# A change to a kernel

A Trainium2 kernel in raw Bass. Each change is traced through the code before it is run; then its result is given, and at the end why.

## The inputs

From the reference program:

~~~python
kernel_name = 'mk_flamingo_gated_d2_seqx_r8_6f0e6f'
~~~

The reference program's inputs, by name, type and shape:

~~~text
x: float32 [16, 128, 256]
ctx_2048: float32 [16, 128, 256]
mask_Bx1x2048_fk1: float32 [16, 1, 256]
g_xattn: float32 [2]
g_ffn: float32 [2]
L0_xattn_Wq: float32 [128, 128]
L0_xattn_bq: float32 [128]
L0_xattn_Wk: float32 [128, 128]
L0_xattn_bk: float32 [128]
L0_xattn_Wv: float32 [128, 128]
L0_xattn_bv: float32 [128]
L0_ffn_router_weight: float32 [8, 256]
L0_ffn_gate_up_proj: float32 [8, 352, 256]
L0_ffn_down_proj: float32 [8, 256, 176]
L0_ffn_sh_gate_w: float32 [704, 256]
L0_ffn_sh_up_w: float32 [704, 256]
L0_ffn_sh_down_w: float32 [256, 704]
L0_ffn_shared_gate_w: float32 [1, 256]
L1_xattn_Wq: float32 [256, 2048]
L1_xattn_Wk: float32 [256, 512]
L1_xattn_Wv: float32 [256, 512]
L1_xattn_Wo: float32 [2048, 256]
L1_xattn_q_norm_w: float32 [128]
L1_xattn_k_norm_w: float32 [128]
L1_ffn_w_gate: float32 [1024, 256]
L1_ffn_w_up: float32 [1024, 256]
L1_ffn_w_down: float32 [256, 1024]
~~~

## The kernel

This version passes the check below. Parts that the changes do not touch are left out, as marked.

~~~python
from contextlib import ExitStack
import numpy as np
import concourse.bass as bass
from concourse import mybir
F32 = mybir.dt.float32
F32R = mybir.dt.float32r
BF16 = mybir.dt.bfloat16
ALU = mybir.AluOpType
ACT = mybir.ActivationFunctionType
AX = mybir.AxisListType
B, S, D = 16, 128, 256
P = 128
# ... lines 13 to 20 left out
ROUND = 12582912.0
class Batch:
    def __init__(self, number, half, parity):
        self.number, self.half, self.parity = number, half, parity
    def plus(self, n):
        parity = self.parity + n
        return Batch(self.number + n, self.half + parity // 2, parity % 2)
def fixed(n):
    return Batch(n, n // 2, n % 2)
def wait(engine, semaphore, value):
    if isinstance(value, int) and value <= 0:
        return
    engine.wait_ge(semaphore, value)
def paired_loop(engine, first, last, step):
    with engine.Fori(first // 2, last // 2) as half:
        for parity in range(2):
            step(Batch(half * 2 + parity, half, parity))
def attention0(nc, ctx_mem, shared, x, ctx, mask, wq, wk, wv, bq, bk, bv, consts):
    xres, ident, gates = shared["x"], shared["ident"], shared["gates"]
    def sb(name, shape, dt=F32):
        return ctx_mem.enter_context(nc.sbuf_tensor(name, shape, dt))
# ... lines 42 to 57 left out
    xn = sb("a_xn", [P, D])
# ... lines 59 to 88 left out
    with nc.Block() as block:
        @block.sync
        def _(sp):
# ... lines 92 to 131 left out
            def step(b):
                load(b.plus(2))
                distribute(b.plus(1))
            for n in range(2):
                step(fixed(n))
            paired_loop(sp, 2, B - 2, step)
            distribute(fixed(B - 1))
        @block.tensor
        def _(pe):
            def project_qk(b):
# ... lines 142 to 145 left out
                nc.tensor.matmul(misc[:, 0:D], w_sb[:, 0, :], xn[:], start=True, stop=True)
# ... lines 147 to 211 left out
            def step(b, one=True, two=True):
                done = 0
                for tile, halves in zip(range(1, 7), (0, 3, 3, 3, 3, 4)):
                    turn = [halves // 3, halves // 3, halves - halves // 3 * 2] if one else [0] * 3
                    pass2(b, tile)
                    if two and tile == 1:
                        project_qk(b.plus(2))
                    if not one and tile == 5:
                        wait(pe, s["bit_sums"], 4)
                        nc.tensor.matmul(misc[:, 0:3], ones[:], bit_sum[:], start=True, stop=True).then_inc(s["bit_mean"], 1)
                    if one and tile == 2:
                        project_v(b.plus(1), int(two))
                    for part in range(3):
                        for _ in range(turn[part]):
                            pass1(b.plus(1), done)
                            done += 1
                        if part < 2:
                            weigh(b, tile - 1, part)
                pass2(b, 7)
                for k in range(2):
                    weigh(b, 6, k)
                    if one and k == 0:
                        transpose_max(b.plus(1), int(two))
                if one:
                    pass2(b.plus(1), 0)
                for k in range(2):
                    weigh(b, 7, k)
            for n in range(2):
                step(fixed(n))
            paired_loop(pe, 2, B - 2, step)
# ... lines 242 to 244 left out
        def _(dve):
# ... lines 246 to 264 left out
            def normalise(b):
                wait(dve, s["qk_psum"], b.number)
                nc.vector.tensor_scalar(xn[:], xres[:, b.number, :], mv[:, b.number, 0:1],
                                        rstd[:, bass.ds(b.number, 1)],
                                        ALU.subtract, ALU.mult).then_inc(s["xn_ready"], 1)
            def full_qk(b):
                wait(dve, s["qk_psum"], b.number + 1)
                wait(dve, s["split_done"], 2 * b.number)
                for i in range(2):
                    nc.vector.scalar_tensor_tensor(full[i][:], misc[:, i * D:(i + 1) * D], bias[:, i:i + 1],
                                                   maskb[:, b.number, :], ALU.add, ALU.mult).then_inc(s["full_done"], 1)
# ... lines 276 to 292 left out
            def value_bias(b):
                wait(dve, s["v_psum"], b.number + 1)
                wait(dve, s["vst_ready"], 4 * b.number)
                nc.vector.tensor_tensor(vt[:], misc[:, 0:D].rearrange("p (c n) -> p c n", c=2),
                                        bv_row[:].unsqueeze(1).broadcast_to([P, 2, P]), ALU.add).then_inc(s["vt_ready"], 1)
# ... lines 298 to 309 left out
            def finish(b):
# ... lines 311 to 316 left out
                nc.vector.tensor_tensor(xres[:, b.number, :], xres[:, b.number, :], tmp[:], ALU.add).then_inc(s["fin_done"], 1)
# ... lines 318 to 334 left out
            def step(b, one=True, two=True, before=True):
                def reduce(first, last):
                    if one:
                        for half in range(first, last):
                            reduce_max(b.plus(1), half)
                if two:
                    normalise(b.plus(2))
                if one:
                    stack_k(b.plus(1))
                if two:
                    full_qk(b.plus(2))
                    split_qk(b.plus(2))
                reduce(0, 3)
                if one:
                    value_bias(b.plus(1))
                reduce(3, 6)
                if before:
                    inverse(b.plus(-1))
                reduce(6, 9)
                if before:
                    finish(b.plus(-1))
                reduce(9, 16)
            step(fixed(0), before=False)
            step(fixed(1))
            paired_loop(dve, 2, B - 2, step)
# ... lines 360 to 363 left out
            for i in range(3):
                nc.vector.tensor_reduce(bit_sum[:, i:i + 1], bit_f[:, i, :], AX.X, ALU.add,
# ... lines 366 to 375 left out
            for i in range(3):
                dve.wait_ge(s["bit_chain"], i + 3)
                nc.vector.tensor_scalar(bit_f[:, i, :], bit_f[:, i, :], -1.0, ROUND,
                                        ALU.max, ALU.add).then_inc(s["bit_chain"], 1)
            for i in range(3):
                dve.wait_ge(s["bit_chain"], i + 6)
                nc.vector.tensor_scalar(shared["bit_w"][i][:], bit_f[:, i, :], ROUND, None, ALU.subtract)
# ... lines 383 to 385 left out
        def _(act):
# ... lines 387 to 395 left out
            def shift(b):
                wait(act, s["mt_ready"], b.number + 1)
                nc.scalar.activation(qst[b.parity][96:96 + HEADS0, :, :],
                                     misc[0:HEADS0, 0:D].unsqueeze(1).broadcast_to([HEADS0, GROUPS, D]),
# ... lines 400 to 421 left out
            def step(b, one=True, before=True):
                for tile in range(8):
                    exps(b, tile)
                    if before and tile == 0:
                        evacuate(b.plus(-1))
                    if one and tile == 0:
                        stack_q(b.plus(1))
                if one:
                    shift(b.plus(1))
            step(fixed(0), before=False)
            step(fixed(1))
            paired_loop(act, 2, B - 2, step)
# ... lines 434 to 437 left out
        def _(pool):
            def settle():
                pool.nop(nofuse=True)
            def mask_rows(b):
# ... lines 442 to 445 left out
                settle()
                for g in range(GROUPS):
                    nc.gpsimd.tensor_scalar(krep[96:128, g, :], mrow[b.parity][96:128, :],
                                            cst[96:128, C_KA:C_KA + 1], cst[96:128, C_KB + g:C_KB + g + 1],
                                            ALU.mult, ALU.add).then_inc(s["q3_krep"], 1)
                wait(pool, s["q_stacked"], b.number)
                wait(pool, s["q3_krep"], 4 * (b.number + 1))
                settle()
                nc.gpsimd.tensor_scalar(qrep[96:128, :, :],
                                        mrow[b.parity][96:128, :].unsqueeze(1).broadcast_to([32, GROUPS, D]),
                                        cst[96:128, C_QA:C_QA + 1], cst[96:128, C_QB:C_QB + 1],
                                        ALU.mult, ALU.add).then_inc(s["q3_qrep"], 1)
            def stack_k(b):
# ... lines 459 to 461 left out
                settle()
# ... lines 463 to 465 left out
            def place_v(b):
# ... lines 467 to 470 left out
                settle()
                for c in range(2):
                    for half in range(2):
                        first = vst[b.parity][:, c, 8 * half:8 * half + 8, :]
                        flat = first.rearrange("p h n -> p (h n)")
                        out = bass.AP(flat.tensor, flat.offset + 64 * half, [list(flat.ap[0]), [P + 8, 8], [1, 8]])
# ... lines 477 to 496 left out
            def step(b):
                stack_k(b.plus(1))
                place_v(b.plus(1))
                mask_rows(b.plus(2))
            for n in range(2):
                step(fixed(n))
            paired_loop(pool, 2, B - 2, step)
            stack_k(fixed(B - 1))
            place_v(fixed(B - 1))
TILES, GROUPS_OF_TILES = 4, 4
TOK = TILES * S
EXPERTS = 8
# ... lines 509 to 511 left out
def mixture(nc, mem, shared, weights, router, select, rank):
    xres, ident, gates, stats = shared["x"], shared["ident"], shared["gates"], shared["stats"]
    def sb(name, shape, dt=F32):
        return mem.enter_context(nc.sbuf_tensor("m_" + name, shape, dt))
# ... lines 516 to 527 left out
    xn = sb("xn", [P, TILES, D])
# ... lines 529 to 550 left out
    names = """in0 stage0 stage1 stage2 stage3 eps_done aggr sqrt_done rstd_done sel_done hi_w lo_w
# ... lines 552 to 556 left out
    with nc.Block() as block:
# ... lines 558 to 566 left out
        def _(pe):
            def transpose_x(n, kc):
# ... lines 569 to 574 left out
                for t in range(TILES):
                    last = nc.tensor.transpose(misc[:, t * S:(t + 1) * S], xn[:, t, kc * P:(kc + 1) * P], ident[:])
# ... lines 577 to 583 left out
            def transpose_logits(n):
                wait(pe, s["logit_read"], n + 1)
                pe.nop(nofuse=True)
# ... lines 587 to 676 left out
        def _(dve):
            def normalise(n):
                wait(dve, s["tr_ready"], 2 * n)
                for t in range(TILES):
                    b = TILES * n + t
                    nc.vector.tensor_scalar(xn[:, t, :], xres[:, b, :], mv[:, b, 0:1], rstd[:, bass.ds(b, 1)],
# ... lines 683 to 693 left out
            def route_a(n):
# ... lines 695 to 698 left out
                chain(nc.vector.tensor_tensor(e[:, :, 0:EXPERTS], logits[:, :, 0:EXPERTS],
                                              r1[:].unsqueeze(2).broadcast_to([P, TILES, EXPERTS]), ALU.subtract), base + 2)
                chain(nc.vector.tensor_scalar(e[:, :, EXPERTS:], logits[:, :, EXPERTS:EXPERTS + 1], -1.0, None, ALU.mult), base + 3)
            def pick(base, src, w):
                wide = [P, TILES, EXPERTS]
                chain(nc.vector.tensor_reduce(r1[:], src, AX.X, ALU.max), base + 1)
                chain(nc.vector.tensor_tensor(w[:], src, r1[:].unsqueeze(2).broadcast_to(wide), ALU.is_equal), base + 2)
                chain(nc.vector.tensor_tensor(w[:], w[:], rank_sb[:], ALU.mult), base + 3)
                chain(nc.vector.tensor_reduce(r1[:], w[:], AX.X, ALU.max), base + 4)
                chain(nc.vector.tensor_tensor(w[:], w[:], r1[:].unsqueeze(2).broadcast_to(wide), ALU.is_equal), base + 5)
            def route_b(n):
# ... lines 710 to 714 left out
                ins = nc.vector.scalar_tensor_tensor(w2[:], w1[:], -4.0, probs, ALU.mult, ALU.add)
                chain(ins, base + 9)
                wide = [P, TILES, EXPERTS]
                chain(nc.vector.tensor_reduce(r1[:], w2[:], AX.X, ALU.max), base + 10)
                chain(nc.vector.tensor_tensor(w2[:], w2[:], r1[:].unsqueeze(2).broadcast_to(wide), ALU.is_equal), base + 11)
                chain(nc.vector.tensor_tensor(w2[:], w2[:], rank_sb[:], ALU.mult), base + 12)
                chain(nc.vector.tensor_reduce(r1[:], w2[:], AX.X, ALU.max), base + 13)
                chain(nc.vector.tensor_tensor(w2[:], w2[:], r1[:].unsqueeze(2).broadcast_to(wide), ALU.is_equal), base + 14)
                chain(nc.vector.tensor_tensor(w1[:], w1[:], w2[:], ALU.add), base + 15)
# ... lines 724 to 727 left out
            def route_c(n):
                base = COMB * n
                wide = [P, TILES, EXPERTS]
                probs = e[:, :, 0:EXPERTS]
                chain2(nc.vector.tensor_tensor(w1[:], w1[:], probs, ALU.mult), base + 1)
                chain2(nc.vector.tensor_reduce(r1[:], w1[:], AX.X, ALU.add), base + 2)
                chain2(nc.vector.reciprocal(r1[:], r1[:]), base + 3)
                chain2(nc.vector.tensor_tensor(comb_f[:, :, 0:EXPERTS], w1[:],
                                               r1[:].unsqueeze(2).broadcast_to(wide), ALU.mult), base + 4)
                chain2(nc.vector.tensor_scalar(e[:, :, EXPERTS:], e[:, :, EXPERTS:], 1.0, None, ALU.add), base + 5)
# ... lines 738 to 761 left out
            def add_y(n, half):
                wait(dve, s["y_ready"], 2 * n + half + 1)
                tiles = xres[:, bass.ds(TILES * n + 2 * half, 2), :].rearrange("p t d -> p (t d)")
                nc.vector.scalar_tensor_tensor(tiles, misc[:], gates[:, 2:3], tiles, ALU.mult,
                                               ALU.add).then_inc(s["y_read"], 1)
# ... lines 767 to 795 left out
            last.then_inc(s["aggr"], 1)
            dve.wait_ge(s["in0"], 48)
            nc.vector.tensor_copy(select_r[:], select_f[:]).then_inc(s["sel_done"], 1)
            dve.wait_ge(s["sqrt_done"], 1)
# ... lines 800 to 816 left out
        def _(act):
# ... lines 818 to 870 left out
            act.wait_ge(s["aggr"], 1)
            act.wait_ge(s["eps_done"], 1)
            nc.scalar.activation(rstd[:], mv[:, :, 1], ACT.Sqrt, bias=eps[:, 0:1]).then_inc(s["sqrt_done"], 1)
# ... lines 874 to 886 left out
KV, HPK = 4, 4
# ... lines 888 to 890 left out
def attention1(nc, mem, shared, weights, norm_w, ctx):
    xres, ident, gates, stats = shared["x"], shared["ident"], shared["gates"], shared["stats"]
    def sb(name, shape, dt=F32):
        return mem.enter_context(nc.sbuf_tensor("c_" + name, shape, dt))
# ... lines 895 to 904 left out
    half_neg = sb("half_neg", [P, KV])
    cbuf = [sb(f"ctx{i}", [P, D]) for i in range(2)]
    xn = sb("xn", [P, D])
# ... lines 908 to 912 left out
    rms = sb("rms", [P, 5 * KV])
# ... lines 914 to 930 left out
    names = """in0 stage0 stage1 hi_w lo_w eps_done aggr sqrt_done rstd_done wqk_done ctx_in0 ctx_in1 xn_done
        x_tr x_hi x_lo pj_ready sq_done ssq_done ms_done rms_done mul_done v_read kt_tr kt_read qt_tr qt_read
# ... lines 933 to 937 left out
    def spread(ap):
        return ap.unsqueeze(2).broadcast_to([P, 4, 128])
    with nc.Block() as block:
        @block.sync
        def _(sp):
            def step(b):
                wait(sp, s["x_tr"], b.number - 1)
                sp.dma_start(cbuf[b.parity][:], ctx[b.number]).then_inc(s[f"ctx_in{b.parity}"], 16)
# ... lines 946 to 952 left out
            paired_loop(sp, 2, B, step)
        @block.tensor
        def _(pe):
            def transpose_in(b):
# ... lines 957 to 960 left out
                for src, at in ((xn, 0), (cbuf[b.parity], 2)):
# ... lines 962 to 965 left out
            def project(a, c):
# ... lines 967 to 974 left out
                for kc in range(2):
                    row = kc + (2 if c < 2 else 0)
# ... lines 977 to 981 left out
                    nc.tensor.matmul(pj[c % 2][:], in_hi[:, row, :], wh, start=kc == 0, stop=False)
                    nc.tensor.matmul(pj[c % 2][:], in_hi[:, row, :], wl, start=False, stop=False)
                    last = nc.tensor.matmul(pj[c % 2][:], in_lo[:, row, :], wh, start=False, stop=kc == 1)
# ... lines 985 to 1096 left out
            paired_loop(pe, 2, B - 2, step)
# ... lines 1098 to 1100 left out
        def _(dve):
            def normalise(b):
                wait(dve, s["x_tr"], b.number)
                nc.vector.tensor_scalar(xn[:], xres[:, b.number, :], mv[:, b.number, 0:1], rstd[:, bass.ds(b.number, 1)],
# ... lines 1105 to 1110 left out
            def sum_squares(a, k):
                wait(dve, s["sq_done"], 5 * a.number + k + 1)
                nc.vector.tensor_reduce(ssq[:, 4 * k:4 * k + 4], heads(sq[k % 2][:]),
                                        AX.X, ALU.add).then_inc(s["ssq_done"], 1)
            def scale(a, k):
                wait(dve, s["rms_done"], 5 * a.number + k + 1)
# ... lines 1117 to 1123 left out
                nc.vector.tensor_tensor(heads(dst[:]), heads(pj[bank][:]), spread(rms[:, 4 * k:4 * k + 4]),
# ... lines 1125 to 1137 left out
            def total(b, i):
                wait(dve, s["exp_done"], 4 * b.number + i + 1)
                nc.vector.tensor_reduce(tot[:, 4 * i:4 * i + 4], heads(probs[i][:]), AX.X, ALU.add).then_inc(s["sum_done"], 1)
# ... lines 1141 to 1146 left out
            def add_out(b):
                wait(dve, s["out_ready"], 4 * b.number + 4)
                nc.vector.scalar_tensor_tensor(xres[:, b.number, :], out[:, 0:D], gates[:, 1:2], xres[:, b.number, :],
                                               ALU.mult, ALU.add).then_inc(s["x_done"], 1)
                wait(dve, s["x_done"], b.number + 1)
                nc.vector.bn_stats(stats[:, b.number, :], xres[:, b.number, :])
            def step(b, do_b=True, do_a=True, do_x=True):
                a = b.plus(1)
                if do_a:
                    sum_squares(a, 0)
                if do_b:
                    shift(b, 0)
                if do_a:
                    scale(a, 0)
                if do_b:
                    total(b, 0)
                    shift(b, 1)
                if do_a:
                    evacuate_k(a)
                    sum_squares(a, 1)
                if do_b:
                    total(b, 1)
                    shift(b, 2)
                if do_a:
                    scale(a, 1)
                    sum_squares(a, 2)
                if do_b:
                    total(b, 2)
                    split_out(b, 0)
                if do_a:
                    scale(a, 2)
                    sum_squares(a, 3)
                if do_b:
                    shift(b, 3)
                    split_out(b, 1)
                    total(b, 3)
                if do_a:
                    scale(a, 3)
                    sum_squares(a, 4)
                if do_b:
                    split_out(b, 2)
                if do_x:
                    normalise(b.plus(2))
                if do_a:
                    scale(a, 4)
                if do_x:
                    split_in(b.plus(2))
                if do_b:
                    split_out(b, 3)
                    add_out(b)
            nc.vector.memset(eps[:], LN_EPS).then_inc(s["eps_done"], 1)
            nc.vector.memset(half_neg[:], -0.5).then_inc(s["eps_done"], 1)
            for b in range(B):
                last = nc.vector.bn_aggr(mv[:, b, :], stats[:, b, :])
            last.then_inc(s["aggr"], 1)
# ... lines 1202 to 1204 left out
            dve.wait_ge(s["sqrt_done"], 1)
# ... lines 1206 to 1216 left out
            paired_loop(dve, 2, B - 2, step)
# ... lines 1218 to 1220 left out
        def _(act):
# ... lines 1222 to 1251 left out
            def step(b, do_b=True, do_a=True, do_x=True):
                a = b.plus(1)
                if do_a:
                    square(a, 0)
                if do_b:
                    exp(b, 0)
                if do_a:
                    values(a)
                if do_b:
                    exp(b, 1)
                if do_a:
                    square(a, 1)
                if do_b:
                    evacuate_p(b, 0)
                if do_a:
                    square(a, 2)
                if do_b:
                    exp(b, 2)
                    evacuate_p(b, 1)
                    split_out(b, 0)
                if do_a:
                    evacuate_q(a, 0)
                    square(a, 3)
                if do_b:
                    exp(b, 3)
                    split_out(b, 1)
                    evacuate_p(b, 2)
                if do_a:
                    evacuate_q(a, 1)
                    square(a, 4)
                if do_b:
                    split_out(b, 2)
                    evacuate_p(b, 3)
                if do_a:
                    evacuate_q(a, 2)
                if do_x:
                    split_in(b.plus(2))
                if do_b:
                    split_out(b, 3)
                if do_a:
                    evacuate_q(a, 3)
            act.wait_ge(s["aggr"], 1)
            act.wait_ge(s["eps_done"], 1)
            nc.scalar.activation(rstd[:], mv[:, :, 1], ACT.Sqrt, bias=eps[:, 0:1]).then_inc(s["sqrt_done"], 1)
            step(fixed(-2), do_b=False, do_a=False)
            for j in range(PIECES):
                wait(act, s[f"stage{j % 2}"], 16 * (j // 2 + 1))
                copy(w_hi[:, j, :], stage[j % 2][:]).then_inc(s["hi_w"], 1)
            step(fixed(-1), do_b=False)
            for n in range(2):
                step(fixed(n))
            paired_loop(act, 2, B - 2, step)
            step(fixed(B - 2), do_x=False)
            step(fixed(B - 1), do_a=False, do_x=False)
        @block.gpsimd
        def _(pool):
            def settle():
                pool.nop(nofuse=True)
            def root(a, k):
                n = 5 * a.number + k
                cols = slice(4 * k, 4 * k + 4)
                wait(pool, s["ssq_done"], n + 1)
                settle()
                nc.gpsimd.tensor_scalar(ms[:, cols], ssq[:, cols], 1.0 / HD1, RMS_EPS, ALU.mult, ALU.add).then_inc(s["ms_done"], 1)
                wait(pool, s["ms_done"], n + 1)
                settle()
                nc.gpsimd.tensor_tensor(rms[:, cols], ms[:, cols], half_neg[:], ALU.pow).then_inc(s["rms_done"], 1)
            def norm(b, i):
                wait(pool, s["inv_done"], 4 * b.number + i + 1)
                settle()
                nc.gpsimd.tensor_tensor(heads(probs[i][:]), heads(probs[i][:]), spread(inv[:, 4 * i:4 * i + 4]),
                                        ALU.mult).then_inc(s["norm_done"], 1)
            def step(b, do_b=True, do_a=True):
                for i in range(4):
                    if do_a:
                        root(b.plus(1), i)
                    if do_b:
                        norm(b, i)
                if do_a:
                    root(b.plus(1), 4)
            pool.wait_ge(s["eps_done"], 2)
            step(fixed(-1), do_b=False)
            for n in range(2):
                step(fixed(n))
            paired_loop(pool, 2, B - 2, step)
            step(fixed(B - 2))
            step(fixed(B - 1), do_a=False)
HCH = FF // P
def bitlinear(nc, mem, shared, out):
    xres, gates, stats = shared["x"], shared["gates"], shared["stats"]
    ident_f = shared["ident"]
    def sb(name, shape, dt=F32):
        return mem.enter_context(nc.sbuf_tensor("d_" + name, shape, dt))
    def ps(name, cols, dt=F32):
        return mem.enter_context(nc.psum_tensor("d_" + name, [P, cols], dt))
    wq = shared["bit_w"]
    wmean = shared["bit_mean"]
# ... lines 1349 to 1354 stand in the diff
    xn = sb("xn", [P, B, D])
    amax = sb("amax", [P, B])
    qs = sb("qs", [P, B])
    unit = sb("unit", [P, B])
    gate_a = sb("gate_a", [P, B])
    up_a = sb("up_a", [P, B])
    down_a = sb("down_a", [P, B])
    xq = sb("xq", [P, B, D], BF16)
    xq_t = [sb(f"xq_t{i}", [P, 2, P], BF16) for i in range(2)]
    sg = [sb(f"sg{i}", [P, FF]) for i in range(2)]
    h = [sb(f"h{i}", [P, FF]) for i in range(2)]
    hs = sb("hs", [P, FF])
    sq = sb("sq", [P, FF])
    ssq = sb("ssq", [P, 2])
    hms = sb("hms", [P, 2])
    hr = sb("hr", [P, 2])
    hmax = sb("hmax", [P, B])
    hunit = sb("hunit", [P, B])
    hqs = sb("hqs", [P, B])
    hq = [sb(f"hq{i}", [P, FF], BF16) for i in range(2)]
    hq_t = [sb(f"hq_t{i}", [P, FF], BF16) for i in range(2)]
    g_ps = ps("g", FF)
    u_ps = ps("u", FF)
# ... lines 1378 to 1384 stand in the diff
    with nc.Block() as block:
        @block.sync
        def _(sp):
            def store(b):
                wait(sp, s["x_done"], b.number + 1)
                sp.dma_start(out[b.number], xres[:, b.number, :]).then_inc(s["stored"], 16)
            for n in range(2):
                store(fixed(n))
            paired_loop(sp, 2, B, store)
            sp.wait_ge(s["stored"], 16 * B)
# ... lines 1395 to 1400 stand in the diff
                last.then_inc(s["xt_ready"], 1)
            def gate_up(b):
                wait(pe, s["xt_read"], b.number + 1)
                for i, (bank, free, ready) in enumerate(((g_ps, "silu_done", "g_ready"), (u_ps, "h_done", "u_ready"))):
                    wait(pe, s[free], b.number)
                    for half in range(2):
                        for kc in range(2):
                            last = nc.tensor.matmul(bank[:, half * 512:(half + 1) * 512], xq_t[b.parity][:, kc, :],
                                                    wq[i][:, kc * FF + half * 512:kc * FF + (half + 1) * 512],
                                                    start=kc == 0, stop=kc == 1)
                    last.then_inc(s[ready], 1)
            def transpose_h(b):
                wait(pe, s["hq_done"], b.number + 1)
                wait(pe, s["ht_read"], b.number)
                for c in range(HCH):
                    last = nc.tensor.transpose(h_tr[:, c * P:(c + 1) * P], hq[b.parity][:, c * P:(c + 1) * P], ident[:])
                last.then_inc(s["ht_ready"], 1)
            def down(b):
                wait(pe, s["ht_read"], b.number + 1)
                wait(pe, s["x_done"], b.number)
                for c in range(HCH):
                    last = nc.tensor.matmul(y_ps[:, 0:D], hq_t[b.parity][:, c * P:(c + 1) * P], wq[2][:, c * D:(c + 1) * D],
                                            start=c == 0, stop=c == HCH - 1)
                last.then_inc(s["y_ready"], 1)
            def step(b, one=True, two=True, behind=2):
                if one:
                    gate_up(b.plus(1))
                if two:
                    transpose_x(b.plus(2))
                if behind > 1:
# ... lines 1431 to 1438 stand in the diff
            for n in range(2):
                step(fixed(n), behind=n)
            paired_loop(pe, 2, B - 2, step)
            step(fixed(B - 2), two=False)
            step(fixed(B - 1), one=False, two=False)
            down(fixed(B - 2))
            transpose_h(fixed(B - 1))
            down(fixed(B - 1))
        @block.vector
        def _(dve):
# ... lines 1449 to 1454 stand in the diff
            last.then_inc(s["aggr"], 1)
            dve.wait_ge(s["sqrt_done"], 1)
            nc.vector.reciprocal(rstd[:], rstd[:]).then_inc(s["x_chain"], 1)
            dve.wait_ge(s["x_chain"], 1)
            for b in range(B):
                last = nc.vector.tensor_scalar(xn[:, b, :], xres[:, b, :], mv[:, b, 0:1], rstd[:, b:b + 1],
                                               ALU.subtract, ALU.mult)
            nc.vector.tensor_tensor(rms[:], rstd[:], rstd[:], ALU.mult).then_inc(s["x_chain"], 1)
            dve.wait_ge(s["x_chain"], 2)
            nc.vector.tensor_tensor(rms[:], rms[:], mv[:, :, 1], ALU.mult).then_inc(s["x_chain"], 1)
            dve.wait_ge(s["x_chain"], 3)
            nc.vector.tensor_scalar(rms[:], rms[:], RMS_EPS, None, ALU.add).then_inc(s["x_chain"], 1)
            nc.vector.tensor_reduce(amax[:], xn[:], AX.X, ALU.max, apply_absolute_value=True).then_inc(s["x_chain"], 1)
            dve.wait_ge(s["rms_done"], 1)
            dve.wait_ge(s["x_chain"], 5)
            nc.vector.tensor_tensor(amax[:], amax[:], rms[:], ALU.mult).then_inc(s["x_chain"], 1)
            dve.wait_ge(s["x_chain"], 6)
# ... lines 1472 to 1477 stand in the diff
            def product(b):
                wait(dve, s["silu_done"], b.number + 1)
                wait(dve, s["u_ready"], b.number + 1)
                wait(dve, s["sq_done"], b.number - 1)
                nc.vector.scalar_tensor_tensor(h[b.parity][:], u_ps[:], col(up_a, b), sg[b.parity][:],
                                               ALU.mult, ALU.mult).then_inc(s["h_done"], 1)
            def largest(b):
                wait(dve, s["h_done"], b.number + 1)
                nc.vector.tensor_reduce(col(hmax, b), h[b.parity][:], AX.X, ALU.max,
                                        apply_absolute_value=True).then_inc(s["max_done"], 1)
            def scales(b):
                n = b.number
                wait(dve, s["pow_done"], n + 1)
                wait(dve, s["max_done"], n + 1)
                nc.vector.tensor_scalar(col(hmax, b), col(hmax, b), hr[:, b.parity:b.parity + 1], Q_EPS, ALU.mult, ALU.max).then_inc(s["h_chain"], 1)
                wait(dve, s["h_chain"], 4 * n + 1)
                nc.vector.tensor_scalar(col(hunit, b), col(hmax, b), 1.0 / 127, None, ALU.mult).then_inc(s["h_chain"], 1)
                wait(dve, s["h_chain"], 4 * n + 2)
                nc.vector.reciprocal(col(hqs, b), col(hunit, b)).then_inc(s["h_chain"], 1)
                nc.vector.tensor_scalar(col(down_a, b), col(hunit, b), wmean[:, 2:3], gates[:, 3:4],
                                        ALU.mult, ALU.mult).then_inc(s["h_chain"], 1)
            def quantise(b):
                wait(dve, s["h_chain"], 4 * b.number + 4)
                wait(dve, s["hq_done"], b.number)
                nc.vector.tensor_scalar(hs[:], h[b.parity][:], hr[:, b.parity:b.parity + 1], col(hqs, b),
                                        ALU.mult, ALU.mult).then_inc(s["hs_done"], 1)
                wait(dve, s["hs_done"], b.number + 1)
                wait(dve, s["ht_ready"], b.number - 1)
                nc.vector.tensor_scalar(hq[b.parity][:], hs[:], ROUND, ROUND, ALU.add, ALU.subtract).then_inc(s["hq_done"], 1)
            def add_y(b):
                wait(dve, s["y_ready"], b.number + 1)
                nc.vector.scalar_tensor_tensor(xres[:, b.number, :], y_ps[:, 0:D], col(down_a, b), xres[:, b.number, :],
                                               ALU.mult, ALU.add).then_inc(s["x_done"], 1)
            def step(b, one=True, behind=2):
                if one:
                    product(b.plus(1))
                scales(b)
                quantise(b)
                if one:
                    largest(b.plus(1))
                if behind > 1:
                    add_y(b.plus(-2))
            product(fixed(0))
            largest(fixed(0))
            for n in range(2):
                step(fixed(n), behind=n)
            paired_loop(dve, 2, B - 2, step)
            step(fixed(B - 2))
            step(fixed(B - 1), one=False)
            for n in range(B - 2, B):
                add_y(fixed(n))
        @block.scalar
        def _(act):
            def evacuate_x(b):
                wait(act, s["xt_ready"], b.number + 1)
                wait(act, s["u_ready"], b.number - 1)
                nc.scalar.activation(xq_t[b.parity][:].rearrange("p a n -> p (a n)"), x_tr[:],
                                     ACT.Copy).then_inc(s["xt_read"], 1)
            def silu(b):
                wait(act, s["g_ready"], b.number + 1)
                wait(act, s["h_done"], b.number - 1)
                nc.scalar.activation(sg[b.parity][:], g_ps[:], ACT.Silu,
                                     scale=gate_a[:, bass.ds(b.number, 1)]).then_inc(s["silu_done"], 1)
            def square(b):
                wait(act, s["h_done"], b.number + 1)
                wait(act, s["sq_done"], b.number)
                nc.scalar.activation(sq[:], h[b.parity][:], ACT.Square,
                                     accum_out=ssq[:, b.parity:b.parity + 1]).then_inc(s["sq_done"], 1)
            def evacuate_h(b):
                wait(act, s["ht_ready"], b.number + 1)
                wait(act, s["y_ready"], b.number - 1)
                nc.scalar.activation(hq_t[b.parity][:], h_tr[:], ACT.Copy).then_inc(s["ht_read"], 1)
            act.wait_ge(s["aggr"], 1)
            act.wait_ge(s["set_done"], 1)
            nc.scalar.activation(rstd[:], mv[:, :, 1], ACT.Sqrt, bias=eps[:, 0:1]).then_inc(s["sqrt_done"], 1)
            evacuate_x(fixed(0))
            act.wait_ge(s["w_chain"], 1)
            silu(fixed(0))
            evacuate_x(fixed(1))
            square(fixed(0))
            def step(b, one=True, two=True, behind=2):
                if one:
                    silu(b.plus(1))
                if two:
                    evacuate_x(b.plus(2))
                if behind > 0:
                    evacuate_h(b.plus(-1))
                if one:
                    square(b.plus(1))
            for n in range(2):
                step(fixed(n), behind=n)
            paired_loop(act, 2, B - 2, step)
            step(fixed(B - 2), two=False)
            step(fixed(B - 1), one=False, two=False)
# ... lines 1572 to 1599 stand in the diff
        def sb(name, shape):
            return kept.enter_context(nc.sbuf_tensor(name, shape, F32))
        shared = {"x": sb("x", [S, B, D]),
                  "stats": sb("stats", [S, B, 6]),
                  "ident": sb("ident", [P, P]), "gates": sb("gates", [P, 4]), "ident_dram": ident,
                  "gates_dram": gates, "mask_col_dram": mask_col, "bit_dram": bit_w, "semaphores": kept,
                  "bit_mean": sb("bit_mean", [P, 3]),
                  "bit_w": [kept.enter_context(nc.sbuf_tensor(f"bit_w{i}", [P, 2 * FF], BF16)) for i in range(3)]}
        with ExitStack() as mem:
            attention0(nc, mem, shared, x, ctx, mask, wq0, wk0, wv0, bq0, bk0, bv0, consts)
        with ExitStack() as mem:
            mixture(nc, mem, shared, mix_w, router, select, rank)
        with ExitStack() as mem:
            attention1(nc, mem, shared, att_w, norm_w, ctx)
        with ExitStack() as mem:
            bitlinear(nc, mem, shared, out)
def attention0_consts():
    c = np.zeros((P, CONST_COLS), np.float32)
    for head in range(GH):
        for quadrant in range(3):
            c[32 * quadrant + HD0 * head:32 * quadrant + HD0 * (head + 1), head] = 1
        c[96 + head:96 + HEADS0:GH, head] = 1
        c[112:116, head] = 1
    c[112:114, 4], c[112:116, 5] = -1, 1
    c[114, 6], c[115, 6] = NEG_HI, NEG_LO
    for group in range(GROUPS):
        c[96 + GH * group:96 + GH * (group + 1), 7 + group] = 1
        c[[112, 114], 7 + group], c[[113, 115], 7 + group] = -NEG_HI, -NEG_LO
    return c
def expert_rows(expert, shared_expert):
    rows = np.zeros((CHUNKS * P, D), np.float32)
    n = expert.shape[0] * expert.shape[1]
    rows[:n] = expert.reshape(n, D)
    rows[n:n + shared_expert.shape[0]] = shared_expert
    return rows
def pack_mixture(gate_up, down, sh_gate, sh_up, sh_down):
    inner = gate_up.shape[1] // 2
    parts = []
    for expert, one in ((gate_up[:, :inner], sh_gate), (gate_up[:, inner:], sh_up)):
        rows = expert_rows(expert, one)
        parts.append(rows.reshape(CHUNKS, P, 2, P).transpose(0, 3, 2, 1).reshape(CHUNKS, P, D))
    parts.append(expert_rows(down.transpose(0, 2, 1), sh_down.T).reshape(CHUNKS, P, D))
    return np.concatenate(parts, axis=2)
def select_matrix(inner, shared_inner):
    owner = np.concatenate([np.repeat(np.arange(EXPERTS), inner), np.full(shared_inner, EXPERTS)])
    select = np.zeros((SEL_ROWS, CHUNKS * P), np.float32)
    rows = np.arange(owner.size)
    select[owner, rows] = 1
    select[SEL_ROWS // 2 + owner, rows] = 1
    return select
def pack_attention1(wk, wv, wq, wo):
    halves = slice(0, P), slice(P, D)
    pieces = [np.concatenate([wk[h], wv[h]], axis=1) for h in halves]
    pieces += [wq[h][:, c * 1024:(c + 1) * 1024] for h in halves for c in range(2)]
    pieces += list(wo.reshape(KV, HPK, HD1, D).transpose(0, 2, 1, 3).reshape(KV, HD1, HPK * D))
    return np.stack(pieces)
def pack_bitlinear(*weights):
    return np.stack([w.T.reshape(w.shape[1] // P, P, w.shape[0]).transpose(1, 0, 2).reshape(P, -1) for w in weights])
def kernel(**inputs):
    import concourse.bacc as bacc
    from concourse.bass_utils import run_bass_kernel_spmd
    a = {name: np.asarray(value) for name, value in inputs.items()}
    mask = a["mask_Bx1x2048_fk1"]
    l0 = {n: a["L0_ffn_" + n] for n in ("gate_up_proj", "down_proj", "sh_gate_w", "sh_up_w", "sh_down_w")}
    router = np.concatenate([a["L0_ffn_router_weight"], a["L0_ffn_shared_gate_w"]])
    layout = {
        "x": a["x"], "ctx": a["ctx_2048"], "mask": mask,
        "mask_col": mask.reshape(B, 2, P).transpose(2, 0, 1),
        "gates": np.concatenate([a["g_xattn"], a["g_ffn"]]).reshape(1, 4),
        "wq0": a["L0_xattn_Wq"].T, "wk0": a["L0_xattn_Wk"].T, "wv0": a["L0_xattn_Wv"].T,
        "bq0": a["L0_xattn_bq"].reshape(P, 1), "bk0": a["L0_xattn_bk"].reshape(P, 1),
        "bv0": a["L0_xattn_bv"].reshape(1, P),
        "consts": attention0_consts(), "ident": np.eye(P, dtype=np.float32),
        "mix_w": pack_mixture(*l0.values()),
        "router": router.T.reshape(2, P, EXPERTS + 1).transpose(1, 0, 2),
        "select": select_matrix(l0["gate_up_proj"].shape[1] // 2, l0["sh_gate_w"].shape[0]),
        "rank": np.tile(np.arange(EXPERTS, 0, -1, dtype=np.float32), (P, TILES, 1)),
        "att_w": pack_attention1(*(a["L1_xattn_" + n] for n in ("Wk", "Wv", "Wq", "Wo"))),
        "norm_w": np.stack([a["L1_xattn_q_norm_w"], a["L1_xattn_k_norm_w"]], axis=1),
        "bit_w": pack_bitlinear(*(a["L1_ffn_" + n] for n in ("w_gate", "w_up", "w_down"))),
# ... lines 1680 to 1691 left out
~~~

## The check

Each version is built for the chip and then run in the instruction-level simulator with its race detector on. The run must end, and the outputs must be finite and agree with the reference within bounds. A version can fail by a data race, a semaphore race, a deadlock, NaN or inf, wrong values, a read of memory that it has not written, or a refusal by the build. The simulator fills memory that was never written with NaN and refuses most reads of bytes that still belong to an earlier tile. The race detector takes semaphore waits and drains, with what follows from them, as order. Queue order serves between TensorE's matmuls and transposes, except in the row-tile case below; on another engine it does not order a compute instruction's write after an earlier compute instruction's read, whatever the distance. It also counts as data races, when nothing orders them, two engines on one PSUM bank and 32-partition quadrant, reads included; two matmuls from different row tiles of one tiling mode into one bank and quadrant; and two Pool instructions in which different Q7 cores both read or both write the same 16 partitions, the cores being counted from each operand's start partition. A wait on an engine's compute instruction covers its earlier compute instructions. Most reads of SBUF or PSUM bytes last written under another tensor's name are refused, padding included.

## Change 1, to the kernel above

~~~diff
--- before.py
+++ after.py
@@ -1349,6 +1349,7 @@
     ident = sb("ident", [P, P], BF16)
     eps = sb("eps", [P, 1])
     half_neg = sb("half_neg", [P, B])
+    magic = sb("magic", [P, 1])
     mv = sb("mv", [P, B, 2])
     rstd = sb("rstd", [P, B])
     rms = sb("rms", [P, B])
@@ -1378,7 +1379,7 @@
     h_tr = ps("h_tr", FF, BF16)
     x_tr = ps("x_tr", 2 * P, BF16)
     y_ps = ps("y", 512)
-    names = """set_done aggr sqrt_done x_chain rms_done xq_done w_chain xt_ready xt_read
+    names = """set_done aggr sqrt_done x_chain rms_done xq_done xq_steps rq_done w_chain xt_ready xt_read
         g_ready u_ready silu_done h_done sq_done max_done ms_done pow_done h_chain hs_done hq_done
         ht_ready ht_read y_ready x_done stored""".split()
     s = {n: shared["semaphores"].enter_context(nc.semaphore("d_" + n)) for n in names}
@@ -1395,6 +1396,7 @@
         @block.tensor
         def _(pe):
             def transpose_x(b):
+                wait(pe, s["xq_done"], b.number + 1)
                 wait(pe, s["xt_read"], b.number)
                 for kc in range(2):
                     last = nc.tensor.transpose(x_tr[:, kc * P:(kc + 1) * P], xq[:, b.number, kc * P:(kc + 1) * P], ident[:])
@@ -1431,8 +1433,7 @@
                     down(b.plus(-2))
                 if behind > 0:
                     transpose_h(b.plus(-1))
-            pe.wait_ge(s["set_done"], 3)
-            pe.wait_ge(s["xq_done"], B)
+            pe.wait_ge(s["set_done"], 4)
             transpose_x(fixed(0))
             gate_up(fixed(0))
             transpose_x(fixed(1))
@@ -1449,6 +1450,7 @@
             col = lambda t, b: t[:, bass.ds(b.number, 1)]
             nc.vector.memset(eps[:], LN_EPS).then_inc(s["set_done"], 1)
             nc.vector.memset(half_neg[:], -0.5).then_inc(s["set_done"], 1)
+            nc.vector.memset(magic[:, 0:1], ROUND).then_inc(s["set_done"], 1)
             nc.vector.tensor_copy(ident[:], ident_f[:]).then_inc(s["set_done"], 1)
             for b in range(B):
                 last = nc.vector.bn_aggr(mv[:, b, :], stats[:, b, :])
@@ -1472,6 +1474,8 @@
             nc.vector.tensor_scalar(unit[:], amax[:], Q_EPS, 1.0 / 127, ALU.max, ALU.mult).then_inc(s["x_chain"], 1)
             dve.wait_ge(s["x_chain"], 7)
             nc.vector.reciprocal(qs[:], unit[:]).then_inc(s["x_chain"], 1)
+            dve.wait_ge(s["x_chain"], 8)
+            nc.vector.tensor_tensor(amax[:], rms[:], qs[:], ALU.mult).then_inc(s["rq_done"], 1)
             nc.vector.tensor_scalar(gate_a[:], unit[:], wmean[:, 0:1], None, ALU.mult).then_inc(s["w_chain"], 1)
             nc.vector.tensor_scalar(up_a[:], unit[:], wmean[:, 1:2], None, ALU.mult).then_inc(s["w_chain"], 1)
             dve.wait_ge(s["w_chain"], 2)
@@ -1572,28 +1576,42 @@
             evacuate_h(fixed(B - 1))
         @block.gpsimd
         def _(pool):
-            pool.wait_ge(s["set_done"], 2)
-            pool.wait_ge(s["x_chain"], 4)
-            nc.gpsimd.tensor_tensor(rms[:], rms[:], half_neg[:], ALU.pow).then_inc(s["rms_done"], 1)
-            pool.wait_ge(s["x_chain"], 8)
-            for b in range(B):
-                nc.gpsimd.tensor_scalar(xn[:, b, :], xn[:, b, :], rms[:, b:b + 1], qs[:, b:b + 1], ALU.mult,
-                                        ALU.mult).then_inc(s["rms_done"], 1)
-            for b in range(B):
-                pool.wait_ge(s["rms_done"], b + 2)
-                nc.gpsimd.tensor_scalar(xq[:, b, :], xn[:, b, :], ROUND, ROUND, ALU.add,
+            wide = [P, D]
+            def settle():
+                pool.nop(nofuse=True)
+            def round_x(b):
+                row = xn[:, b.number, :]
+                settle()
+                nc.gpsimd.tensor_tensor(row, row, amax[:, bass.ds(b.number, 1)].broadcast_to(wide),
+                                        ALU.mult).then_inc(s["xq_steps"], 1)
+                wait(pool, s["xq_steps"], 2 * b.number + 1)
+                settle()
+                nc.gpsimd.tensor_tensor(row, row, magic[:].broadcast_to(wide), ALU.add).then_inc(s["xq_steps"], 1)
+                wait(pool, s["xq_steps"], 2 * b.number + 2)
+                settle()
+                nc.gpsimd.tensor_tensor(xq[:, b.number, :], row, magic[:].broadcast_to(wide),
                                         ALU.subtract).then_inc(s["xq_done"], 1)
             def inverse_root(b):
                 wait(pool, s["sq_done"], b.number + 1)
-                pool.nop(nofuse=True)
+                settle()
                 at = slice(b.parity, b.parity + 1)
                 nc.gpsimd.tensor_scalar(hms[:, at], ssq[:, at], 1.0 / FF, RMS_EPS, ALU.mult, ALU.add).then_inc(s["ms_done"], 1)
                 wait(pool, s["ms_done"], b.number + 1)
-                pool.nop(nofuse=True)
+                settle()
                 nc.gpsimd.tensor_tensor(hr[:, at], hms[:, at], half_neg[:, 0:1], ALU.pow).then_inc(s["pow_done"], 1)
-            for n in range(2):
+            def step(b):
+                inverse_root(b)
+                round_x(b.plus(AHEAD))
+            AHEAD = 4
+            pool.wait_ge(s["set_done"], 4)
+            pool.wait_ge(s["x_chain"], 4)
+            nc.gpsimd.tensor_tensor(rms[:], rms[:], half_neg[:], ALU.pow).then_inc(s["rms_done"], 1)
+            pool.wait_ge(s["rq_done"], 1)
+            for n in range(AHEAD):
+                round_x(fixed(n))
+            paired_loop(pool, 0, B - AHEAD, step)
+            for n in range(B - AHEAD, B):
                 inverse_root(fixed(n))
-            paired_loop(pool, 2, B, inverse_root)
 def program(nc, x, ctx, mask, mask_col, gates, wq0, wk0, wv0, bq0, bk0, bv0, consts, ident,
             mix_w, router, select, rank, att_w, norm_w, bit_w, out):
     with ExitStack() as kept:
~~~

### Trace

1. Hunks in order.
 - New SBUF `magic` [P, 1] F32.
 - New semaphores `xq_steps`, `rq_done`.
 - `transpose_x` gains `wait(pe, s["xq_done"], b.number + 1)`.
 - PE start: `set_done` 3 becomes 4, and the wait for `xq_done` B goes.
 - DVE start: a memset of `magic` with `set_done`, between `half_neg` and `ident`.
 - DVE: a wait for `x_chain` 8, then `amax = rms * qs` with `rq_done`.
 - Pool: bulk scaling and rounding of `xn` into `xq` is replaced by `round_x(b)`, three `tensor_tensor` each, run four batches ahead of `inverse_root`. The loop now runs 0 to 11, with a tail of 12 to 15.

2. `set_done`. DVE increments it for `eps` (1), `half_neg` (2), `magic` (3), `ident` (4). ACT waits for 1, which is still `eps`. PE waits for 4, which covers `ident`. Pool waits for 4, which covers `half_neg` and `magic`. All increments come from one engine. `magic` is written over its full one column under its own name before any read.

3. Does the reuse of `amax` overwrite something still needed? The `x_chain` counts are: `rstd` 1, `rms` square 2, times variance 3, plus epsilon 4, reduce into `amax` 5, `amax * rms` 6, `unit` 7, `qs` 8. The last reader of the old `amax` is `unit`, and `dve.wait_ge(s["x_chain"], 7)` follows it before `reciprocal`. The new write stands after the wait for 8, so it is ordered after that read and sees `qs`. It reads `rms` after Pool's power, because DVE waited on `rms_done` 1 earlier. `gate_a` and `up_a` use `unit`, not `amax`. No later line printed writes `amax`, so Pool's reads stay valid.

4. `rms_done` formerly reached 17 and now reaches 1. The only printed waiter is `dve.wait_ge(s["rms_done"], 1)`, so nothing starves.

5. First write of `xn` by Pool. DVE writes all rows, then reads them in the reduce with `x_chain` 5, which DVE waits for before proceeding. `rq_done` comes later still, and a wait on an engine's compute instruction covers its earlier compute instructions. Pool waits for `rq_done` 1 before `round_x(fixed(0))`. Both the write and the reduce's read are ordered.

6. `round_x` by hand. Batch 0: multiply raises `xq_steps` to 1; wait for 1; add raises it to 2; wait for 2; subtract writes `xq[:, 0, :]` and raises `xq_done` to 1. Batch 1 waits for 3 and 4. Batch 15 waits for 31 and 32. Each wait separates its instruction from the previous write of the same row, and different batches use different rows. The next multiply, which raises `xq_steps` to 2b + 3, is issued after the wait for 2b + 2, so no wait can be met by a stray increment. Consecutive subtracts are separated by the waits of the next batch, so `xq_done` climbs in batch order.

7. Do the Q7 cores meet? Every operand of `round_x` starts at partition 0 and covers 128 partitions, so each core stays in its own 16. The Trainium skill's GPSIMD page warns that consecutive Pool instructions are no barrier across cores; here the dependent pairs also carry waits. All operands are in SBUF, and the output cast to BF16 was there before. `amax[:, ...]` and `magic[:]` are [P, 1] views broadcast along the free dimension to [P, 256], which is an ordinary zero step.

8. Indices. `paired_loop(pool, 0, B - AHEAD, step)` gives half 0 to 5, so b is 0 to 11. `b.plus(4)` adds 4 to the number and 2 to the half, keeping parity. `round_x` covers 0 to 3 and then 4 to 15; `inverse_root` covers 0 to 11 and then 12 to 15. `AHEAD` is assigned before `step` is called.

9. Can the interleaving lock up? `round_x(4)` follows `inverse_root(0)`, which needs `sq_done` 1.
 - ACT's `square(fixed(0))` follows `evacuate_x(fixed(1))`, needing `transpose_x(1)` and thus `xq_done` 2, available from the four leading rounds.
 - In general PE `step(b)` asks for `transpose_x(b + 2)`, hence `round_x(b + 2)`, hence `inverse_root(b - 2)`.
 - That needs `square(b - 2)`, placed in ACT `step(b - 3)` after `evacuate_x(b - 1)`, which rests on `transpose_x(b - 1)` from PE `step(b - 3)`. The chain goes back in time.
 - PE `step(5)`: `transpose_x(7)` needs `inverse_root(3)`, which needs `square(3)` from ACT `step(2)`.
 - The end: `transpose_x(15)` in PE `step(13)` needs `inverse_root(11)`, so `square(11)` from ACT `step(10)`.
 - `transpose_h(b - 1)` needs `pow_done` b, from `inverse_root(b - 1)`, which stands behind `round_x(b + 2)`; that again needs only `inverse_root(b - 2)` and earlier. There is no cycle.

10. Did the removed `xq_done` B wait cover anything else? PE then read only finished rows of `xq`. Now `transpose_x(b)` reads row b after `xq_done` b + 1, while Pool writes other rows. The bank `x_tr` is still guarded by `xt_read`; the other banks keep their waits.

11. Are `hms` and `hr` still safe on reuse by parity? `inverse_root(b)` waits for `sq_done` b + 1, thus `h_done` b + 1, thus `product(b)` in DVE `step(b - 1)`. That follows `scales(b - 2)`, which waited for `pow_done` b - 1, and `quantise(b - 2)`, whose `hr` read is closed by the `hs_done` wait. Old readers are done.

12. Values. `xn * (rms * qs)` replaces `(xn * rms) * qs`: an ulp-level change, able to flip a rounding only very near a half. Storing the sum with `ROUND` in fp32 gives the integer, and the subtraction is exact; integers to 127 fit BF16. `magic` holds four bytes per partition. Two more semaphores join an allocation whose total stands in left-out lines; the Trainium skill gives 256 per core, and the printed lines show no overrun.

13. The riskiest new access is Pool's in-place write of `xn` with `amax` as scale; `pool.wait_ge(s["rq_done"], 1)`, after DVE's wait for `x_chain` 8, closes it. The interleaved waits form no cycle. The forecast is that the version passes.

Verdict before the run: it passes the check (chance of passing: 88 in 100).

### Result

The version passed the check.

## Why change 1 passed

A near version failed with a data race:

~~~text
RaceCondition: Single-core race (core 0)
READ(d_qs) without proper synchronization with prior op WRITE(d_qs) which is DVE instruction #1586, but this READ is only synchronized with DVE instructions through #1585.
Prior Instruction I-8692 : DVE Reciprocal wait:S[d_x_chain]>=7 out=[dt.float32@d_qs_set:[[16, 128], [1, 16]]] in=[dt.float32@d_unit_set:[[16, 128], [1, 16]]]  update:S[d_x_chain]++1
Current Instruction I-8693 : DVE TensorTensor out=[dt.float32@d_amax_set:[[16, 128], [1, 16]]] in=[dt.float32@d_rms_set:[[16, 128], [1, 16]], dt.float32@d_qs_set:[[16, 128], [1, 16]]] op=AluOpType.mult  update:S[d_rq_done]++1
~~~

From that version to this one:

~~~diff
--- before.py
+++ after.py
@@ -1475,4 +1475,5 @@
             dve.wait_ge(s["x_chain"], 7)
             nc.vector.reciprocal(qs[:], unit[:]).then_inc(s["x_chain"], 1)
+            dve.wait_ge(s["x_chain"], 8)
             nc.vector.tensor_tensor(amax[:], rms[:], qs[:], ALU.mult).then_inc(s["rq_done"], 1)
             nc.vector.tensor_scalar(gate_a[:], unit[:], wmean[:, 0:1], None, ALU.mult).then_inc(s["w_chain"], 1)
~~~

The easiest place to break was the new product `nc.vector.tensor_tensor(amax[:], rms[:], qs[:], ALU.mult)`, which stands directly behind the instruction that makes one of its inputs, `nc.vector.reciprocal(qs[:], unit[:])`. Both run on the Vector engine. The old code read `qs` only on Pool, behind `pool.wait_ge(s["x_chain"], 8)`; the change removes that reader and creates one on the Vector queue.

The line that keeps it right is `dve.wait_ge(s["x_chain"], 8)`. The reciprocal is the eighth increment of `x_chain`, so the wait is met only when `qs` is written.

The near version lacks just this line. Its last wait there was `x_chain` 7, met by the write of `unit`, and the message says the same: READ(d_qs) by I-8693 against the write by I-8692, DVE instruction #1586, synchronized only through #1585.

The deciding rule is in the message, and the Trainium skill's VectorE page agrees: the DRAIN does not make a same-engine read-after-write safe. On a chip the near version could therefore read a stale `qs`; not run.

Pool's scaling then waits on `rq_done`, whose increment comes from the ordered product. In the round steps, `xq_steps` 2b + 1 and 2b + 2 order each row's dependent instructions.

The trace in hindsight. The forecast was right. Step 3 decided it: it counts `x_chain` to 8 at `qs` and places the new product after the wait for 8, the very line the near version lacks. Step 13 names Pool's scaling as the riskiest access, but closes it through that same wait.

Recounted: `rms_done` reached 1 + 16 = 17 before and 1 now; `xq_steps` ends at 32; `round_x` covers 4 + 12 batches; `square(11)` stands in ACT `step(10)`.

Step 12 left the semaphore total to left-out lines; the pass shows the build accepted it. The pass also settles the rounding doubt for these inputs and the lock-up question of step 9 in the simulator.

To carry over. When a change adds a Vector instruction that reads what the Vector instruction just before it writes, count the semaphore to the producer's own increment and check that a wait for that value, or an explicit drain, stands between them; a wait for the previous value does not cover the producer's write.
